# A change to a kernel

A Trainium2 kernel in Tile for eight cores. Each change is traced through the code before it is run; then its result is given, and at the end why.

## The inputs

From the reference program:

~~~python
kernel_name = 'mk_recurrent_d1_jaxref_r8_281d79'
~~~

The reference program's inputs, by name, type and shape, before any split over the cores:

~~~text
L0_attn_x: bfloat16 [16, 256, 128]
L0_attn_Wq: bfloat16 [128, 128]
L0_attn_Aq: bfloat16 [128, 8]
L0_attn_Bq: bfloat16 [8, 128]
L0_attn_Wk: bfloat16 [128, 128]
L0_attn_Ak: bfloat16 [128, 8]
L0_attn_Bk: bfloat16 [8, 128]
L0_attn_Wv: bfloat16 [128, 128]
L0_attn_Av: bfloat16 [128, 8]
L0_attn_Bv: bfloat16 [8, 128]
L0_attn_Wp: bfloat16 [128, 128]
L0_ffn_W1: bfloat16 [8, 128, 512]
L0_ffn_b1: bfloat16 [8, 512]
L0_ffn_W2: bfloat16 [8, 512, 128]
L0_ffn_b2: bfloat16 [8, 128]
L0_ffn_Wr: bfloat16 [128, 8]
L0_ffn_br: bfloat16 [8]
~~~

## The kernel

This version passes the check below.

~~~python
import numpy as np
import ml_dtypes
import concourse.bass as bass
import concourse.tile as tile
from concourse import mybir
from concourse.libnrt import PhysicalAddress, get_dma_mask_from_physical, logical_to_physical_core_id
BF = mybir.dt.bfloat16
F16 = mybir.dt.float16
F32 = mybir.dt.float32
ACTF = mybir.ActivationFunctionType
OP = mybir.AluOpType
AX = mybir.AxisListType
NEG = -1.0e30
MROW = 11
MSC = 64.0
def input_shard_spec():
    return {"L0_attn_x": (("core_a", "core_b", "hbm"), None, None)}
def _bc(ap, axis, n):
    shape = list(ap.shape)
    shape[axis] = n
    return ap.broadcast_to(shape)
def _consts():
    ident = np.eye(128)
    mask = np.where(np.arange(128)[None, :] > np.arange(128)[:, None], NEG, 0.0)
    jt = np.zeros((128, 256))
    for p in range(128):
        if p % 32 in (8, 9, 10):
            jt[p] = np.arange(256)
        if p % 32 == MROW:
            jt[p] = MSC
    start = 2.0 ** (-(2.0 ** (-(4 - 3))))
    slopes = [np.float32(start * start**i) for i in range(16)]
    al = np.zeros((128, 4), np.float32)
    for g in range(4):
        for r in range(4):
            s = np.float32(slopes[4 * g + r])
            for k in range(3):
                part = np.float32(s.astype(ml_dtypes.bfloat16))
                al[32 * r + 8 + k, g] = -part
                s = np.float32(s - part)
    rank = np.tile(8.0 - np.arange(8), (128, 1))
    return (
        np.concatenate([ident, al, rank], axis=1).astype(ml_dtypes.bfloat16),
        np.concatenate([jt, mask, mask.T], axis=1).astype(ml_dtypes.bfloat16),
    )
def kernel(tc, ins, outs):
    nc = tc.nc
    x_d = ins["L0_attn_x"]
    out = outs[0]
    ca_np, cb_np = _consts()
    ca_d = nc.inline_tensor(ca_np, name="ca")
    cb_d = nc.inline_tensor(cb_np, name="cb")
    with (
        tc.sbuf_pool(name="s", bufs=1) as s,
        tc.sbuf_pool(name="w", bufs=2) as w,
        tc.psum_pool(name="pa", bufs=2) as pa,
        tc.psum_pool(name="pf", bufs=2) as pf,
        tc.psum_pool(name="py", bufs=1) as py,
        tc.psum_pool(name="pm", bufs=1) as pm,
    ):
        x = s.tile([128, 2, 2, 128], BF, name="x")
        ca = s.tile([128, 140], BF, name="ca")
        cb = s.tile([128, 512], BF, name="cb")
        la = s.tile([128, 3, 32], BF, name="la")
        lb = s.tile([128, 128], BF, name="lb")
        wqkv = s.tile([128, 3, 128], BF, name="wqkv")
        wp = s.tile([128, 128], BF, name="wp")
        wr = s.tile([128, 8], BF, name="wr")
        br = s.tile([128, 8], BF, name="br")
        b1 = s.tile([8, 512], BF, name="b1")
        b2 = s.tile([8, 128], BF, name="b2")
        w1 = s.tile([128, 8, 512], BF, name="w1")
        w2 = s.tile([128, 8, 4, 128], BF, name="w2")
        nc.vector.memset(la[:], 0.0)
        nc.sync.dma_start(out=x[:], in_=x_d[:, :, :].rearrange("b (p c) d -> p b c d", c=2))
        nc.scalar.dma_start(out=ca[:], in_=ca_d[:, :])
        for i, n in enumerate("qkv"):
            (nc.sync, nc.sync, nc.scalar)[i].dma_start(out=la[:, i, 0:8], in_=ins["L0_attn_A" + n][:, :])
            nc.gpsimd.dma_start(out=lb[32 * i : 32 * i + 8, :], in_=ins["L0_attn_B" + n][:, :])
        for i, n in enumerate("qkv"):
            (nc.scalar, nc.sync, nc.sync)[i].dma_start(out=wqkv[:, i], in_=ins["L0_attn_W" + n][:, :])
        nc.sync.dma_start(out=wr[:], in_=ins["L0_ffn_Wr"][:, :])
        nc.sync.dma_start(out=cb[:], in_=cb_d[:, :])
        nc.gpsimd.dma_start(out=br[:], in_=_bc(ins["L0_ffn_br"][:].unsqueeze(0), 0, 128))
        nc.sync.dma_start(out=b1[:], in_=ins["L0_ffn_b1"][:, :])
        for h in range(2):
            es = slice(4 * h, 4 * h + 4)
            nc.sync.dma_start(out=w1[:, es], in_=ins["L0_ffn_W1"][es].rearrange("e d h -> d e h"))
            nc.sync.dma_start(out=w2[:, es], in_=ins["L0_ffn_W2"][es].rearrange("e (p c) d -> p e c d", c=4))
        nc.sync.dma_start(out=b2[:], in_=ins["L0_ffn_b2"][:, :])
        nc.sync.dma_start(out=wp[:], in_=ins["L0_attn_Wp"][:, :])
        ident = ca[:, 0:128]
        alb = ca[:, 128:132]
        rank = ca[:, 132:140]
        jt = cb[:, 0:256]
        mask2 = _bc(cb[:, 256:384].unsqueeze(1), 1, 2)
        maskT2 = _bc(cb[:, 384:512].unsqueeze(1), 1, 2)
        tiny = s.tile([128, 4], F32, name="tiny")
        mhalf = s.tile([128, 4], F32, name="mhalf")
        wz = s.tile([128, 512], BF, name="wz")
        every = [s.tile([128, 7, 256], BF, name=f"every{b}") for b in range(2)]
        nc.vector.memset(tiny[:], 1.0)
        nc.vector.memset(wz[:], 0.0)
        tiny3 = s.tile([128, 4], F32, name="tiny3")
        nc.scalar.activation(tiny3[:], tiny[:], ACTF.Exp)
        nc.gpsimd.memset(mhalf[:], -0.5)
        psel = s.tile([128, 16, 32], BF, name="psel")
        nc.vector.memset(psel[:], 0.0)
        nc.vector.memset(every[0][:], 0.0)
        nc.vector.memset(every[1][:, 3:7], 0.0)
        nc.gpsimd.memset(every[1][:, 0:3], 0.0)
        ones = s.tile([128, 128], BF, name="ones")
        nc.gpsimd.memset(ones[:], 1.0)
        nc.gpsimd.tensor_copy(psel[:, :, 0:8], ident.rearrange("p (h d) -> p h d", d=8))
        psel = psel[:].rearrange("p h d -> p (h d)")
        pz = py.tile([128, 512], F32, name="pz", tag="y")
        for _ in range(6):
            nc.tensor.matmul(pz[:], wz[:, 0:128], wz[:], start=True, stop=True)
        st = s.tile([128, 4, 6], F32, name="st")
        mv = s.tile([128, 4, 2], F32, name="mv")
        rstd = s.tile([128, 4], F32, name="rstd")
        xn = s.tile([128, 4, 128], F16, name="xn")
        xc = x[:].rearrange("p b c d -> p (b c) d")
        for c in range(4):
            nc.vector.bn_stats(st[:, c], xc[:, c])
        for c in range(4):
            nc.vector.bn_aggr(mv[:, c], st[:, c])
        ve = s.tile([128, 4], F32, name="ve")
        nc.vector.tensor_scalar(ve[:], mv[:, :, 1], 1e-5, None, OP.add)
        nc.gpsimd.tensor_tensor(rstd[:], ve[:], mhalf[:], OP.pow)
        nmr = s.tile([128, 1], F32, name="nmr")
        nc.vector.scalar_tensor_tensor(nmr[:], mv[:, 3:4, 0], -1.0, rstd[:, 3:4], OP.mult, OP.mult)
        nc.scalar.activation(xn[:, 3], xc[:, 3], ACTF.Identity, bias=nmr[:], scale=rstd[:, 3:4])
        for c in range(3):
            nc.vector.tensor_scalar(xn[:, c], xc[:, c], mv[:, c, 0:1], rstd[:, c : c + 1], OP.subtract, OP.mult)
        al = s.tile([128, 4], F32, name="al")
        nc.vector.tensor_copy(al[:], alb)
        aT = s.tile([96, 128], BF, name="aT")
        ps = pf.tile([96, 128], BF, name="paT", tag="f")
        nc.tensor.transpose(ps[:], la[:].rearrange("p n r -> p (n r)"), ident)
        nc.scalar.activation(aT[:], ps[:], ACTF.Copy, scale=2.0)
        xT = s.tile([128, 4, 128], BF, name="xT")
        pt = pf.tile([128, 4, 128], BF, name="pt", tag="f")
        for c in range(4):
            nc.tensor.transpose(pt[:, c], xc[:, c], ident)
        nc.scalar.copy(xT[:], pt[:])
        pab = pa.tile([128, 2, 512], F32, name="pab", tag="a")
        pav = pm.tile([128, 128], F32, name="pav", tag="m")
        for i in range(3):
            dst = pab[:, i, 0:128] if i < 2 else pav[:]
            nc.tensor.matmul(dst, aT[32 * i : 32 * i + 8, :], lb[32 * i : 32 * i + 8, :], start=True, stop=True)
        we = s.tile([128, 3, 128], F16, name="we")
        nc.vector.tensor_tensor(we[:, 0:2], pab[:, :, 0:128], wqkv[:, 0:2], OP.add)
        nc.vector.tensor_tensor(we[:, 2], pav[:], wqkv[:, 2], OP.add)
        xnT = s.tile([128, 2, 256], F16, name="xnT")
        ptn = pm.tile([128, 2, 2, 128], F32, name="ptn", tag="m")
        for c in range(4):
            nc.tensor.matmul(ptn[:, c // 2, c % 2], xn[:, c], ident, start=True, stop=True)
        pw = pa.tile([128, 2, 512], F32, name="pw", tag="a")
        nc.tensor.matmul(pw[:, 0], we[:, 0], psel, start=True, stop=True)
        nc.tensor.matmul(pw[:, 1], we[:, 1], psel, start=True, stop=True)
        pwv = pf.tile([128, 128], F32, name="pwv", tag="f")
        nc.tensor.matmul(pwv[:], we[:, 2], ident, start=True, stop=True)
        wqT = s.tile([128, 512], F16, name="wqT")
        wkT = s.tile([128, 512], F16, name="wkT")
        wvT = s.tile([128, 128], F16, name="wvT")
        nc.scalar.activation(wqT[:], pw[:, 0], ACTF.Copy, scale=1.0 / np.sqrt(8.0))
        nc.scalar.copy(wkT[:], pw[:, 1])
        nc.scalar.copy(wvT[:], pwv[:])
        nc.scalar.copy(xnT[:, 0].rearrange("d (p c) -> d p c", c=2), ptn[:, 0].rearrange("d c p -> d p c"))
        nc.vector.tensor_copy(xnT[:, 1].rearrange("d (p c) -> d p c", c=2), ptn[:, 1].rearrange("d c p -> d p c"))
        xnT2 = xnT[:].rearrange("d b t -> d (b t)")
        qT, kT = [], []
        for g in range(4):
            ps = pa.tile([128, 2, 512], F32, name="pqk", tag="a")
            nc.tensor.matmul(ps[:, 0], wqT[:, g * 128 : g * 128 + 128], xnT2, start=True, stop=True)
            nc.tensor.matmul(ps[:, 1], wkT[:, g * 128 : g * 128 + 128], xnT2, start=True, stop=True)
            qg = s.tile([128, 2, 256], F16, name=f"qT{g}")
            nc.scalar.activation(qg[:].rearrange("p b t -> p (b t)"), ps[:, 0], ACTF.Identity, bias=al[:, g : g + 1])
            kg = s.tile([128, 2, 256], F16, name=f"kT{g}")
            nc.vector.tensor_tensor(
                kg[:], ps[:, 1].rearrange("p (b t) -> p b t", b=2), _bc(jt.unsqueeze(1), 1, 2), OP.add
            )
            qT.append(qg)
            kT.append(kg)
        nm = [s.tile([128, 4, 32], BF, name=f"nm{i}") for i in range(2)]
        mT = [s.tile([128, 128], F16, name=f"mT{i}") for i in range(8)]
        for i in range(2):
            nc.gpsimd.memset(nm[i][:], 0.0)
        prl = pm.tile([128, 5, 8], F32, name="prl", tag="m")
        for c in range(4):
            nc.tensor.matmul(prl[:, c], xT[:, c], wr[:], start=True, stop=True)
        nc.tensor.matmul(prl[:, 4], ones[:], wr[:], start=True, stop=True)
        lg = s.tile([128, 5, 8], F32, name="lg")
        nc.scalar.copy(lg[:], prl[:])
        lgc = s.tile([128, 4, 8], F32, name="lgc")
        nc.gpsimd.tensor_tensor(lgc[:], _bc(mv[:, :, 0:1], 2, 8), _bc(lg[:, 4:5], 1, 4), OP.mult)
        nc.gpsimd.tensor_tensor(lgc[:], lg[:, 0:4], lgc[:], OP.subtract)
        nc.gpsimd.tensor_tensor(lgc[:], lgc[:], _bc(rstd[:].unsqueeze(2), 2, 8), OP.mult)
        nc.gpsimd.tensor_tensor(lgc[:], lgc[:], _bc(br[:].unsqueeze(1), 1, 4), OP.add)
        lmx = s.tile([128, 4], F32, name="lmx")
        nc.vector.tensor_reduce(lmx[:], lgc[:], axis=AX.X, op=OP.max)
        eqm = s.tile([128, 4, 8], F32, name="eqm")
        nc.vector.tensor_tensor(eqm[:], lgc[:], _bc(lmx[:].unsqueeze(2), 2, 8), OP.is_equal)
        nc.gpsimd.tensor_tensor(eqm[:], eqm[:], _bc(rank.unsqueeze(1), 1, 4), OP.mult)
        idx = s.tile([128, 4], BF, name="idx")
        nc.vector.tensor_reduce(idx[:], eqm[:], axis=AX.X, op=OP.max)
        pidx = pm.tile([128, 2, 2, 128], F32, name="pidx", tag="m")
        for c in range(4):
            nc.tensor.matmul(
                pidx[:, c // 2, c % 2], _bc(idx[:, c : c + 1], 1, 128), ident, start=True, stop=True
            )
        idxb = s.tile([128, 2, 256], BF, name="idxb")
        for b in range(2):
            nc.scalar.copy(idxb[:, b].rearrange("d (p c) -> d p c", c=2), pidx[:, b].rearrange("d c p -> d p c"))
        b1T = s.tile([128, 4, 8], F32, name="b1T")
        xm = s.tile([128, 8, 512], BF, name="xm")
        idxb2 = idxb[:].rearrange("d b t -> d (b t)")
        def ffn_bias():
            ps = pf.tile([128, 4, 8], F32, name="pb1", tag="f")
            b1v = b1[:].rearrange("e (p c) -> e p c", c=4)
            for c in range(4):
                nc.tensor.matmul(ps[:, c], b1v[:, :, c], ident[0:8, 0:8], start=True, stop=True)
            nc.scalar.copy(b1T[:], ps[:])
        def ffn_mask(e):
            mk = w.tile([128, 512], BF, name="mk")
            nc.vector.tensor_scalar(mk[:], idxb2, float(8 - e), None, OP.is_equal)
            nc.gpsimd.tensor_tensor(xm[:, e], mk[:], xnT2, OP.mult)
        v1 = s.tile([128, 4, 16, 9], F16, name="v1")
        nc.gpsimd.memset(v1[:], 1.0)
        def vproj():
            ps = pm.tile([128, 4, 128], F32, name="pv", tag="m")
            for c in range(4):
                nc.tensor.matmul(ps[:, c], xnT2[:, c * 128 : c * 128 + 128], wvT[:], start=True, stop=True)
            nc.scalar.copy(v1[:, :, :, 0:8], ps[:].rearrange("p c (h d) -> p c h d", d=8))
        wpT = s.tile([128, 128], BF, name="wpT")
        def wp_prep():
            ps = pf.tile([128, 128], BF, name="pwp", tag="f")
            nc.tensor.transpose(ps[:], wp[:], ident)
            nc.scalar.activation(wpT[:], ps[:], ACTF.Copy, scale=0.5)
        yT = py.tile([128, 512], F32, name="yT", tag="y")
        hq = []
        def ffn_up(n):
            e, c = divmod(n, 4)
            w1v = w1[:, e].rearrange("d (p c) -> d p c", c=4)
            ps = pf.tile([128, 512], F32, name="ph", tag="f")
            nc.tensor.matmul(ps[:], w1v[:, :, c], xm[:, e], start=True, stop=True)
            h = w.tile([128, 512], BF, name="h", bufs=4)
            if n % 5 < 3:
                nc.scalar.activation(h[:], ps[:], ACTF.Relu, bias=b1T[:, c, e : e + 1])
            else:
                nc.vector.tensor_scalar(h[:], ps[:], b1T[:, c, e : e + 1], 0.0, OP.add, OP.max)
            hq.append((e, c, h))
        def ffn_down():
            e, c, h = hq.pop(0)
            nc.tensor.matmul(yT[:], w2[:, e, c], h[:], start=(e == 0 and c == 0), stop=False)
            if e == 7 and c == 3:
                ob = _bc(ones[0:8, 0:1], 1, 512)
                nc.tensor.matmul(yT[:], b2[:], ob, start=False, stop=True)
        mx = [s.tile([128, 4, 4, 3], F32, name=f"mx{b}") for b in range(2)]
        def rows(n):
            b, g, rr = n // 8, (n // 2) % 4, n % 2
            return b, g, rr
        def s1(n):
            b, g, rr = rows(n)
            S = pa.tile([128, 2, 512], F32, name="S", tag="a")
            for k in range(2):
                r = 2 * rr + k
                q = qT[g][32 * r : 32 * r + MROW, b]
                kk = kT[g][32 * r : 32 * r + MROW, b]
                nc.tensor.matmul(S[:, k, 0:128], q[:, 0:128], kk[:, 0:128], start=True, stop=False, skip_group_check=True)
                nc.tensor.matmul(S[:, k, 128:384], q[:, 128:256], kk[:, 0:256], start=False, stop=False, skip_group_check=True)
            return S
        def diag(S, m):
            for k in range(2):
                dg = S[:, k].rearrange("p (n c) -> p n c", c=128)[:, 0:4:2]
                nc.tensor.matmul(dg, ident, m, start=False, stop=True, skip_group_check=True)
        def rowmax(n, S):
            b, g, rr = rows(n)
            diag(S, mask2)
            nc.vector.tensor_reduce(
                mx[b][:, g, 2 * rr : 2 * rr + 2, :],
                S[:, :, 0:384].rearrange("p k (n c) -> p k n c", c=128),
                axis=AX.X,
                op=OP.max,
            )
        def fold(b, g):
            i = 4 * b + g
            t = nm[i % 2]
            nc.vector.tensor_copy(t[:, :, 0], mx[b][:, g, :, 0])
            nc.vector.tensor_tensor(t[:, :, 1], mx[b][:, g, :, 1], mx[b][:, g, :, 2], OP.max)
        def fold_b(b, g):
            i = 4 * b + g
            t = nm[i % 2]
            ps = pf.tile([128, 128], BF, name="pmT", tag="f")
            nc.tensor.transpose(ps[:], t[:].rearrange("p r i -> p (r i)"), ident)
            nc.scalar.activation(mT[i][:], ps[:], ACTF.Copy, scale=-1.0 / MSC)
            for q in range(2):
                nc.sync.dma_start(
                    out=qT[g][MROW : MROW + 97 : 32, b, 128 * q : 128 * q + 128], in_=mT[i][q : q + 97 : 32, :]
                )
        o = s.tile([128, 2, 2, 128], BF, name="o")
        oT = s.tile([128, 2, 256], BF, name="oT")
        pend = {}
        po = {}
        def s2(n):
            b, g, rr = rows(n)
            S = pa.tile([128, 2, 512], F32, name="S", tag="a")
            for k in range(2):
                r = 2 * rr + k
                q = qT[g][32 * r : 32 * r + MROW + 1, b]
                kk = kT[g][32 * r : 32 * r + MROW + 1, b]
                nc.tensor.matmul(S[:, k, 0:256], kk[:, 0:128], q[:, 0:256], start=True, stop=False, skip_group_check=True)
                nc.tensor.matmul(S[:, k, 256:384], kk[:, 128:256], q[:, 128:256], start=False, stop=False, skip_group_check=True)
            return S
        def probs(n, S):
            diag(S, maskT2)
            P = w.tile([128, 2, 384], F16, name="P", bufs=3)
            nc.scalar.activation(P[:], S[:, :, 0:384], ACTF.Exp)
            pend[n] = P
        def pv(n):
            b, g, rr = rows(n)
            P = pend.pop(n)
            if n % 8 == 0:
                po[b] = pm.tile([128, 2, 16, 9], F32, name="po", tag="m")
            p = po[b]
            for k in range(2):
                hh = 4 * g + 2 * rr + k
                nc.tensor.matmul(p[:, 0, hh], P[:, k, 0:128], v1[:, 2 * b, hh], start=True, stop=True, skip_group_check=True)
                nc.tensor.matmul(p[:, 1, hh], P[:, k, 128:256], v1[:, 2 * b, hh], start=True, stop=False, skip_group_check=True)
                nc.tensor.matmul(p[:, 1, hh], P[:, k, 256:384], v1[:, 2 * b + 1, hh], start=False, stop=True, skip_group_check=True)
        def norm(b):
            p = po[b]
            rc = w.tile([128, 2, 16], F32, name="rc")
            nc.vector.reciprocal(rc[:], p[:, :, :, 8])
            nc.vector.tensor_tensor(
                o[:, b].rearrange("p q (h d) -> p q h d", d=8), p[:, :, :, 0:8], _bc(rc[:].unsqueeze(3), 3, 8), OP.mult
            )
        def norm_b(b):
            pt = pf.tile([128, 2, 128], BF, name="poT", tag="f")
            for qb in range(2):
                nc.tensor.transpose(pt[:, qb], o[:, b, qb], ident)
            nc.vector.tensor_copy(oT[:, b], pt[:].rearrange("d q t -> d (q t)"))
        th = s.tile([128, 512], F32, name="th")
        gT = s.tile([128, 2, 256], BF, name="gT")
        gt = s.tile([128, 2, 2, 128], BF, name="gt")
        def gate():
            nc.scalar.activation(th[:], yT[:], ACTF.Tanh, scale=0.5)
            nc.vector.scalar_tensor_tensor(gT[:].rearrange("d b t -> d (b t)"), th[:], 1.0, yT[:], OP.add, OP.mult)
        def gate_b():
            pt = pf.tile([128, 2, 2, 128], BF, name="pgt", tag="f")
            for b in range(2):
                gv = gT[:, b].rearrange("d (p c) -> d p c", c=2)
                for c in range(2):
                    nc.tensor.transpose(pt[:, b, c], gv[:, :, c], ident)
            nc.vector.tensor_copy(gt[:], pt[:])
        res = s.tile([128, 2, 2, 128], BF, name="res")
        def final(b):
            ps = pf.tile([128, 2, 128], F32, name="pao", tag="f")
            ov = oT[:, b].rearrange("d (p c) -> d p c", c=2)
            for c in range(2):
                nc.tensor.matmul(ps[:, c], ov[:, :, c], wpT[:], start=True, stop=True)
            t = w.tile([128, 2, 128], F32, name="t")
            nc.vector.tensor_tensor(t[:], ps[:], gt[:, b], OP.mult)
            nc.vector.tensor_tensor(res[:, b], t[:], x[:, b], OP.add)
        def send(cc, b):
            for arm in tc.SwitchCoreId([mybir.EngineType.Pool], n=256):
                base = arm.logical - arm.logical % 8
                rank_ = arm.logical % 8
                phys0 = logical_to_physical_core_id(base, arm.node_id_4) % 128
                if rank_ == 0:
                    inc = 0
                    for r in range(1, 8):
                        ph = logical_to_physical_core_id(base + r, arm.node_id_4) % 128
                        inc += bin(get_dma_mask_from_physical(ph, phys0)).count("1")
                    if b == 0:
                        cc.wait_entry_barrier(synchronizes=[e[:] for e in every])
                    cc.wait_inc(cc.sems[b], inc, acquire=[every[b][:]])
                else:
                    me = int(arm) % 128
                    pa0 = PhysicalAddress.from_phys(phys0)
                    cc.remote_dma(
                        every[b][:, rank_ - 1],
                        res[:, b].rearrange("p c d -> p (c d)"),
                        remote_sem=cc.sems[b],
                        pid=pa0.pnc,
                        routing_id=pa0.rid,
                        dma_engine_mask=get_dma_mask_from_physical(me, phys0),
                    )
        SK = 5
        N = 16
        st_ = {"f": 0}
        ffn_bias()
        def up(k):
            for _ in range(k):
                if st_["f"] < 32:
                    ffn_up(st_["f"])
                    st_["f"] += 1
        def down(keep):
            while len(hq) > keep:
                ffn_down()
        with tc.collective(replica_groups=[list(range(8))], shared_outs=[e[:] for e in every], sems=2) as cc:
            with tc.manual_schedule(engines={mybir.EngineType.PE, mybir.EngineType.Pool}):
                for e in range(8):
                    ffn_mask(e)
                for i in range(N + SK + 1):
                    j = i - SK
                    Sa = s1(i) if i < N else None
                    Sb = s2(j) if 0 <= j < N else None
                    if Sa is not None:
                        rowmax(i, Sa)
                        if i % 2 == 1:
                            fold(i // 8, (i // 2) % 4)
                    if Sb is not None:
                        probs(j, Sb)
                    if i == 0:
                        vproj()
                    if i >= 2:
                        up(1)
                        down(2)
                        up(1)
                    if i <= N and i >= 2 and i % 2 == 0:
                        fold_b((i - 2) // 8, ((i - 2) // 2) % 4)
                    if j - 1 >= 0:
                        pv(j - 1)
                        if j - 1 == 7:
                            norm(0)
                        if j - 1 == 8:
                            norm_b(0)
                    down(2)
                    if 2 <= i < SK + 2:
                        up(1)
                        down(2)
                    if st_["f"] == 32:
                        down(0)
                    if i == 2:
                        wp_prep()
                    if i == 16:
                        gate()
                    if i == 17:
                        gate_b()
                        final(0)
                norm(1)
                norm_b(1)
                final(1)
            for b in range(2):
                send(cc, b)
        orow = out[:, :, :].rearrange("b (p c) d -> p b (c d)", c=2)
        nc.sync.dma_start(out=orow[:, 0:1], in_=res[:, 0:1].rearrange("p b c d -> p b (c d)"))
        nc.sync.dma_start(out=orow[:, 2:16:2], in_=every[0][:])
        nc.scalar.dma_start(out=orow[:, 1:2], in_=res[:, 1:2].rearrange("p b c d -> p b (c d)"))
        nc.scalar.dma_start(out=orow[:, 3:9:2], in_=every[1][:, 0:3])
        nc.sync.dma_start(out=orow[:, 9:16:2], in_=every[1][:, 3:7])
~~~

## The check

Each version is built for the chip and then run in the instruction-level simulator with its race detector on. The run must end, and the outputs must be finite and agree with the reference within bounds. A version can fail by a data race, a semaphore race, a deadlock, NaN or inf, wrong values, a read of memory that it has not written, or a refusal by the build. The simulator fills memory that was never written with NaN and refuses most reads of bytes that still belong to an earlier tile. Tile gives a tile its slot at its first write; tiles of one tag take their slots in the order in which the code first writes them, while other ready work may be reordered; a deadlock over slots is found when the kernel is built.

## Change 1, to the kernel above

~~~diff
--- before.py
+++ after.py
@@ -113,121 +113,132 @@
         nc.gpsimd.memset(ones[:], 1.0)
         nc.gpsimd.tensor_copy(psel[:, :, 0:8], ident.rearrange("p (h d) -> p h d", d=8))
         psel = psel[:].rearrange("p h d -> p (h d)")
-        pz = py.tile([128, 512], F32, name="pz", tag="y")
-        for _ in range(6):
-            nc.tensor.matmul(pz[:], wz[:, 0:128], wz[:], start=True, stop=True)
-        st = s.tile([128, 4, 6], F32, name="st")
-        mv = s.tile([128, 4, 2], F32, name="mv")
-        rstd = s.tile([128, 4], F32, name="rstd")
-        xn = s.tile([128, 4, 128], F16, name="xn")
-        xc = x[:].rearrange("p b c d -> p (b c) d")
-        for c in range(4):
-            nc.vector.bn_stats(st[:, c], xc[:, c])
-        for c in range(4):
-            nc.vector.bn_aggr(mv[:, c], st[:, c])
-        ve = s.tile([128, 4], F32, name="ve")
-        nc.vector.tensor_scalar(ve[:], mv[:, :, 1], 1e-5, None, OP.add)
-        nc.gpsimd.tensor_tensor(rstd[:], ve[:], mhalf[:], OP.pow)
-        nmr = s.tile([128, 1], F32, name="nmr")
-        nc.vector.scalar_tensor_tensor(nmr[:], mv[:, 3:4, 0], -1.0, rstd[:, 3:4], OP.mult, OP.mult)
-        nc.scalar.activation(xn[:, 3], xc[:, 3], ACTF.Identity, bias=nmr[:], scale=rstd[:, 3:4])
-        for c in range(3):
-            nc.vector.tensor_scalar(xn[:, c], xc[:, c], mv[:, c, 0:1], rstd[:, c : c + 1], OP.subtract, OP.mult)
-        al = s.tile([128, 4], F32, name="al")
-        nc.vector.tensor_copy(al[:], alb)
-        aT = s.tile([96, 128], BF, name="aT")
-        ps = pf.tile([96, 128], BF, name="paT", tag="f")
-        nc.tensor.transpose(ps[:], la[:].rearrange("p n r -> p (n r)"), ident)
-        nc.scalar.activation(aT[:], ps[:], ACTF.Copy, scale=2.0)
-        xT = s.tile([128, 4, 128], BF, name="xT")
-        pt = pf.tile([128, 4, 128], BF, name="pt", tag="f")
-        for c in range(4):
-            nc.tensor.transpose(pt[:, c], xc[:, c], ident)
-        nc.scalar.copy(xT[:], pt[:])
-        pab = pa.tile([128, 2, 512], F32, name="pab", tag="a")
-        pav = pm.tile([128, 128], F32, name="pav", tag="m")
-        for i in range(3):
-            dst = pab[:, i, 0:128] if i < 2 else pav[:]
-            nc.tensor.matmul(dst, aT[32 * i : 32 * i + 8, :], lb[32 * i : 32 * i + 8, :], start=True, stop=True)
-        we = s.tile([128, 3, 128], F16, name="we")
-        nc.vector.tensor_tensor(we[:, 0:2], pab[:, :, 0:128], wqkv[:, 0:2], OP.add)
-        nc.vector.tensor_tensor(we[:, 2], pav[:], wqkv[:, 2], OP.add)
-        xnT = s.tile([128, 2, 256], F16, name="xnT")
-        ptn = pm.tile([128, 2, 2, 128], F32, name="ptn", tag="m")
-        for c in range(4):
-            nc.tensor.matmul(ptn[:, c // 2, c % 2], xn[:, c], ident, start=True, stop=True)
-        pw = pa.tile([128, 2, 512], F32, name="pw", tag="a")
-        nc.tensor.matmul(pw[:, 0], we[:, 0], psel, start=True, stop=True)
-        nc.tensor.matmul(pw[:, 1], we[:, 1], psel, start=True, stop=True)
-        pwv = pf.tile([128, 128], F32, name="pwv", tag="f")
-        nc.tensor.matmul(pwv[:], we[:, 2], ident, start=True, stop=True)
-        wqT = s.tile([128, 512], F16, name="wqT")
-        wkT = s.tile([128, 512], F16, name="wkT")
-        wvT = s.tile([128, 128], F16, name="wvT")
-        nc.scalar.activation(wqT[:], pw[:, 0], ACTF.Copy, scale=1.0 / np.sqrt(8.0))
-        nc.scalar.copy(wkT[:], pw[:, 1])
-        nc.scalar.copy(wvT[:], pwv[:])
-        nc.scalar.copy(xnT[:, 0].rearrange("d (p c) -> d p c", c=2), ptn[:, 0].rearrange("d c p -> d p c"))
-        nc.vector.tensor_copy(xnT[:, 1].rearrange("d (p c) -> d p c", c=2), ptn[:, 1].rearrange("d c p -> d p c"))
-        xnT2 = xnT[:].rearrange("d b t -> d (b t)")
-        qT, kT = [], []
-        for g in range(4):
-            ps = pa.tile([128, 2, 512], F32, name="pqk", tag="a")
-            nc.tensor.matmul(ps[:, 0], wqT[:, g * 128 : g * 128 + 128], xnT2, start=True, stop=True)
-            nc.tensor.matmul(ps[:, 1], wkT[:, g * 128 : g * 128 + 128], xnT2, start=True, stop=True)
-            qg = s.tile([128, 2, 256], F16, name=f"qT{g}")
-            nc.scalar.activation(qg[:].rearrange("p b t -> p (b t)"), ps[:, 0], ACTF.Identity, bias=al[:, g : g + 1])
-            kg = s.tile([128, 2, 256], F16, name=f"kT{g}")
-            nc.vector.tensor_tensor(
-                kg[:], ps[:, 1].rearrange("p (b t) -> p b t", b=2), _bc(jt.unsqueeze(1), 1, 2), OP.add
-            )
-            qT.append(qg)
-            kT.append(kg)
         nm = [s.tile([128, 4, 32], BF, name=f"nm{i}") for i in range(2)]
         mT = [s.tile([128, 128], F16, name=f"mT{i}") for i in range(8)]
         for i in range(2):
             nc.gpsimd.memset(nm[i][:], 0.0)
-        prl = pm.tile([128, 5, 8], F32, name="prl", tag="m")
-        for c in range(4):
-            nc.tensor.matmul(prl[:, c], xT[:, c], wr[:], start=True, stop=True)
-        nc.tensor.matmul(prl[:, 4], ones[:], wr[:], start=True, stop=True)
+        v1 = s.tile([128, 4, 16, 9], F16, name="v1")
+        pz = py.tile([128, 512], F32, name="pz", tag="y")
+        for _ in range(7):
+            nc.tensor.matmul(pz[:], wz[:, 0:128], wz[:], start=True, stop=True)
+        al = s.tile([128, 4], F32, name="al")
+        st = s.tile([128, 4, 6], F32, name="st")
+        mv = s.tile([128, 4, 2], F32, name="mv")
+        ve = s.tile([128, 4], F32, name="ve")
+        rstd = s.tile([128, 4], F32, name="rstd")
+        nmr = s.tile([128, 1], F32, name="nmr")
+        xn = s.tile([128, 4, 128], F16, name="xn")
+        xc = x[:].rearrange("p b c d -> p (b c) d")
+        aT = s.tile([96, 128], BF, name="aT")
+        xT = s.tile([128, 4, 128], BF, name="xT")
+        we = s.tile([128, 3, 128], F16, name="we")
+        wqT = s.tile([128, 512], F16, name="wqT")
+        wkT = s.tile([128, 512], F16, name="wkT")
+        wvT = s.tile([128, 128], F16, name="wvT")
+        xnT = s.tile([128, 2, 256], F16, name="xnT")
+        xnT2 = xnT[:].rearrange("d b t -> d (b t)")
         lg = s.tile([128, 5, 8], F32, name="lg")
-        nc.scalar.copy(lg[:], prl[:])
         lgc = s.tile([128, 4, 8], F32, name="lgc")
-        nc.gpsimd.tensor_tensor(lgc[:], _bc(mv[:, :, 0:1], 2, 8), _bc(lg[:, 4:5], 1, 4), OP.mult)
-        nc.gpsimd.tensor_tensor(lgc[:], lg[:, 0:4], lgc[:], OP.subtract)
-        nc.gpsimd.tensor_tensor(lgc[:], lgc[:], _bc(rstd[:].unsqueeze(2), 2, 8), OP.mult)
-        nc.gpsimd.tensor_tensor(lgc[:], lgc[:], _bc(br[:].unsqueeze(1), 1, 4), OP.add)
         lmx = s.tile([128, 4], F32, name="lmx")
-        nc.vector.tensor_reduce(lmx[:], lgc[:], axis=AX.X, op=OP.max)
         eqm = s.tile([128, 4, 8], F32, name="eqm")
-        nc.vector.tensor_tensor(eqm[:], lgc[:], _bc(lmx[:].unsqueeze(2), 2, 8), OP.is_equal)
-        nc.gpsimd.tensor_tensor(eqm[:], eqm[:], _bc(rank.unsqueeze(1), 1, 4), OP.mult)
         idx = s.tile([128, 4], BF, name="idx")
-        nc.vector.tensor_reduce(idx[:], eqm[:], axis=AX.X, op=OP.max)
-        pidx = pm.tile([128, 2, 2, 128], F32, name="pidx", tag="m")
-        for c in range(4):
-            nc.tensor.matmul(
-                pidx[:, c // 2, c % 2], _bc(idx[:, c : c + 1], 1, 128), ident, start=True, stop=True
+        idxb = s.tile([128, 2, 256], BF, name="idxb")
+        b1T = s.tile([128, 4, 8], F32, name="b1T")
+        qT = [s.tile([128, 2, 256], F16, name=f"qT{g}") for g in range(4)]
+        kT = [s.tile([128, 2, 256], F16, name=f"kT{g}") for g in range(4)]
+        with tc.manual_schedule(
+            engines={mybir.EngineType.PE, mybir.EngineType.DVE, mybir.EngineType.Activation, mybir.EngineType.Pool}
+        ):
+            for c in range(4):
+                nc.vector.bn_stats(st[:, c], xc[:, c])
+            for c in range(4):
+                nc.vector.bn_aggr(mv[:, c], st[:, c])
+            nc.vector.tensor_scalar(ve[:], mv[:, :, 1], 1e-5, None, OP.add)
+            nc.gpsimd.tensor_tensor(rstd[:], ve[:], mhalf[:], OP.pow)
+            nc.vector.tensor_copy(al[:], alb)
+            paT = pf.tile([96, 128], BF, name="paT", tag="f")
+            nc.tensor.transpose(paT[:], la[:].rearrange("p n r -> p (n r)"), ident)
+            nc.scalar.activation(aT[:], paT[:], ACTF.Copy, scale=2.0)
+            pt = pf.tile([128, 4, 128], BF, name="pt", tag="f")
+            for c in range(4):
+                nc.tensor.transpose(pt[:, c], xc[:, c], ident)
+            nc.scalar.copy(xT[:], pt[:])
+            pab = pa.tile([128, 2, 512], F32, name="pab", tag="a")
+            pav = pm.tile([128, 128], F32, name="pav", tag="m")
+            for i in range(3):
+                dst = pab[:, i, 0:128] if i < 2 else pav[:]
+                nc.tensor.matmul(dst, aT[32 * i : 32 * i + 8, :], lb[32 * i : 32 * i + 8, :], start=True, stop=True)
+            nc.vector.tensor_tensor(we[:, 0:2], pab[:, :, 0:128], wqkv[:, 0:2], OP.add)
+            pwq = pf.tile([128, 512], F32, name="pwq", tag="f")
+            nc.tensor.matmul(pwq[:], we[:, 0], psel, start=True, stop=True)
+            pwk = pf.tile([128, 512], F32, name="pwk", tag="f")
+            nc.tensor.matmul(pwk[:], we[:, 1], psel, start=True, stop=True)
+            prl = pa.tile([128, 2, 512], F32, name="prl", tag="a")
+            rl = prl[:, 0, 0:40].rearrange("p (n e) -> p n e", e=8)
+            for c in range(4):
+                nc.tensor.matmul(rl[:, c], xT[:, c], wr[:], start=True, stop=True)
+            nc.tensor.matmul(rl[:, 4], ones[:], wr[:], start=True, stop=True)
+            nc.vector.scalar_tensor_tensor(nmr[:], mv[:, 3:4, 0], -1.0, rstd[:, 3:4], OP.mult, OP.mult)
+            nc.scalar.activation(xn[:, 3], xc[:, 3], ACTF.Identity, bias=nmr[:], scale=rstd[:, 3:4])
+            for c in range(3):
+                nc.vector.tensor_scalar(xn[:, c], xc[:, c], mv[:, c, 0:1], rstd[:, c : c + 1], OP.subtract, OP.mult)
+            nc.vector.tensor_tensor(we[:, 2], pav[:], wqkv[:, 2], OP.add)
+            ptn0 = py.tile([128, 2, 128], F32, name="ptn0", tag="y")
+            ptn1 = pm.tile([128, 2, 128], F32, name="ptn1", tag="m")
+            for c in range(2):
+                nc.tensor.matmul(ptn0[:, c], xn[:, c], ident, start=True, stop=True)
+            nc.tensor.matmul(ptn1[:, 1], xn[:, 3], ident, start=True, stop=True)
+            nc.tensor.matmul(ptn1[:, 0], xn[:, 2], ident, start=True, stop=True)
+            nc.scalar.activation(wqT[:], pwq[:], ACTF.Copy, scale=1.0 / np.sqrt(8.0))
+            nc.vector.tensor_copy(wkT[:], pwk[:])
+            nc.scalar.copy(xnT[:, 0].rearrange("d (p c) -> d p c", c=2), ptn0[:].rearrange("d c p -> d p c"))
+            nc.vector.tensor_copy(xnT[:, 1].rearrange("d (p c) -> d p c", c=2), ptn1[:].rearrange("d c p -> d p c"))
+            nc.scalar.copy(lg[:], rl)
+            nc.gpsimd.tensor_tensor(lgc[:], _bc(mv[:, :, 0:1], 2, 8), _bc(lg[:, 4:5], 1, 4), OP.mult)
+            nc.gpsimd.tensor_tensor(lgc[:], lg[:, 0:4], lgc[:], OP.subtract)
+            nc.gpsimd.tensor_tensor(lgc[:], lgc[:], _bc(rstd[:].unsqueeze(2), 2, 8), OP.mult)
+            nc.gpsimd.tensor_tensor(lgc[:], lgc[:], _bc(br[:].unsqueeze(1), 1, 4), OP.add)
+            nc.gpsimd.memset(v1[:], 1.0)
+            def qk(g):
+                pool, tag = ((pf, "f"), (pf, "f")) if g % 2 == 0 else ((py, "y"), (pm, "m")), None
+                (p0, t0), (p1, t1) = pool
+                pq = p0.tile([128, 512], F32, name="pq", tag=t0)
+                pk = p1.tile([128, 512], F32, name="pk", tag=t1)
+                nc.tensor.matmul(pq[:], wqT[:, g * 128 : g * 128 + 128], xnT2, start=True, stop=True)
+                nc.tensor.matmul(pk[:], wkT[:, g * 128 : g * 128 + 128], xnT2, start=True, stop=True)
+                nc.scalar.activation(
+                    qT[g][:].rearrange("p b t -> p (b t)"), pq[:], ACTF.Identity, bias=al[:, g : g + 1]
+                )
+                nc.vector.tensor_tensor(
+                    kT[g][:], pk[:].rearrange("p (b t) -> p b t", b=2), _bc(jt.unsqueeze(1), 1, 2), OP.add
+                )
+            qk(0)
+            nc.vector.tensor_reduce(lmx[:], lgc[:], axis=AX.X, op=OP.max)
+            nc.vector.tensor_tensor(eqm[:], lgc[:], _bc(lmx[:].unsqueeze(2), 2, 8), OP.is_equal)
+            nc.gpsimd.tensor_tensor(eqm[:], eqm[:], _bc(rank.unsqueeze(1), 1, 4), OP.mult)
+            qk(1)
+            nc.vector.tensor_reduce(idx[:], eqm[:], axis=AX.X, op=OP.max)
+            pwv = pa.tile([128, 2, 512], F32, name="pwv", tag="a")
+            nc.tensor.matmul(pwv[:, 0, 0:128], we[:, 2], ident, start=True, stop=True)
+            b1v = b1[:].rearrange("e (p c) -> e p c", c=4)
+            for c in range(4):
+                nc.tensor.matmul(pwv[:, 1, 8 * c : 8 * c + 8], b1v[:, :, c], ident[0:8, 0:8], start=True, stop=True)
+            nc.scalar.copy(wvT[:], pwv[:, 0, 0:128])
+            nc.scalar.copy(b1T[:].rearrange("p c e -> p (c e)"), pwv[:, 1, 0:32])
+            pidx = pf.tile([128, 2, 2, 128], F32, name="pidx", tag="f")
+            for c in range(4):
+                nc.tensor.matmul(
+                    pidx[:, c // 2, c % 2], _bc(idx[:, c : c + 1], 1, 128), ident, start=True, stop=True
+                )
+            nc.scalar.copy(
+                idxb[:].rearrange("d b (p c) -> d b c p", c=2), pidx[:]
             )
-        idxb = s.tile([128, 2, 256], BF, name="idxb")
-        for b in range(2):
-            nc.scalar.copy(idxb[:, b].rearrange("d (p c) -> d p c", c=2), pidx[:, b].rearrange("d c p -> d p c"))
-        b1T = s.tile([128, 4, 8], F32, name="b1T")
         xm = s.tile([128, 8, 512], BF, name="xm")
         idxb2 = idxb[:].rearrange("d b t -> d (b t)")
-        def ffn_bias():
-            ps = pf.tile([128, 4, 8], F32, name="pb1", tag="f")
-            b1v = b1[:].rearrange("e (p c) -> e p c", c=4)
-            for c in range(4):
-                nc.tensor.matmul(ps[:, c], b1v[:, :, c], ident[0:8, 0:8], start=True, stop=True)
-            nc.scalar.copy(b1T[:], ps[:])
         def ffn_mask(e):
             mk = w.tile([128, 512], BF, name="mk")
             nc.vector.tensor_scalar(mk[:], idxb2, float(8 - e), None, OP.is_equal)
             nc.gpsimd.tensor_tensor(xm[:, e], mk[:], xnT2, OP.mult)
-        v1 = s.tile([128, 4, 16, 9], F16, name="v1")
-        nc.gpsimd.memset(v1[:], 1.0)
         def vproj():
             ps = pm.tile([128, 4, 128], F32, name="pv", tag="m")
             for c in range(4):
@@ -390,7 +401,6 @@
         SK = 5
         N = 16
         st_ = {"f": 0}
-        ffn_bias()
         def up(k):
             for _ in range(k):
                 if st_["f"] < 32:
@@ -405,6 +415,8 @@
                     ffn_mask(e)
                 for i in range(N + SK + 1):
                     j = i - SK
+                    if i in (2, 4):
+                        qk(i // 2 + 1)
                     Sa = s1(i) if i < N else None
                     Sb = s2(j) if 0 <= j < N else None
                     if Sa is not None:
~~~

### Trace

1. The hunks in order.
   - Hunk 1: `nm`, `mT`, `v1` and the small SBUF tiles are declared earlier, and the warm-up loop goes from 6 to 7 matmuls on `pz` (tag "y").
   - The prologue sits in a `tc.manual_schedule` over PE, DVE, Activation and Pool. `pw` splits into `pwq` and `pwk` (tag "f"), `prl` and `pwv` move to tag "a", and `pidx` moves to "f".
   - `ptn` splits into `ptn0` (py, "y") and `ptn1` (pm, "m"). The four-pass qk loop becomes `qk(g)`, called there for g = 0 and 1. `ffn_bias` folds into bank 1 of `pwv`.
   - Hunk 2: the call `ffn_bias()` goes.
   - Hunk 3: in the main loop, `if i in (2, 4): qk(i // 2 + 1)` comes before `s1(i)`.

2. PSUM space. `pa` holds two slots of `[128, 2, 512]` F32, 4096 bytes or two banks each, so 4 banks. `pf` holds 2, `py` 1 and `pm` 1. The total is 8, which the Trainium skill's PSUM page gives as the whole memory. Every new tile fits its tag: `pq` and `pk` take 2048 bytes, `ptn0` 1024, `pidx` 2048. There is no growth.

3. Prologue, tag "f", two slots. The first writes come in the order `paT`, `pt`, `pwq`, `pwk`, `pq`(0), `pk`(0), `pidx`.
   - `pwq` needs the release of `paT`, read by the ACT copy to `aT`, issued earlier. `pwk` needs the release of `pt`, read by `nc.scalar.copy(xT[:], pt[:])`, also earlier.
   - `pq`(0) follows the ACT read of `pwq`, and `pk`(0) follows `nc.vector.tensor_copy(wkT[:], pwk[:])`. `pidx` follows the ACT read of `pq`(0).
   - Each reader stands before the new writer, so there is no cycle.

4. Prologue, tags "a", "m" and "y".
   - "a": `pab`, `prl`, then `pwv`, which needs the DVE add into `we[:, 0:2]`, written earlier.
   - "m": `pav`, then `ptn1`, which needs `nc.vector.tensor_tensor(we[:, 2], pav[:], ...)`. That line stands before `ptn1`, and on DVE it follows only `xn` work that needs `rstd`. `pk`(1) follows the DVE read of `ptn1`.
   - "y": `pz`, which nobody reads, then `ptn0`, then `pq`(1) after the ACT copy into `xnT[:, 0]`.
   - Cross-engine order: ACT runs `aT`, `xT`, `xn[3]`, `wqT`, `xnT[0]`, `lg`, `qT[0]`, `qT[1]`, `wvT`, `b1T`, `idxb`. DVE runs its stats before `al`, `we`, `nmr` and `xn`. Pool's `pow` needs only `ve` and `mhalf`. No engine waits for a line that sits behind its own wait.

5. Operands and shapes. `idxb[:].rearrange("d b (p c) -> d b c p", c=2)` is `[128, 2, 2, 128]`, equal to `pidx[:]`, and stores token 2p + c from chunk c, as before. `b1T` read as `p (c e)` has 32 columns, and the matmuls fill `8 * c : 8 * c + 8` for c = 0..3, so all 32 are written. The view `rl` covers 40 columns as 5 by 8, all written. Pool takes only SBUF operands, `lgc`, `lg`, `mv`, `eqm` and `v1` among them. These close.

6. Shared banks. `pwv` bank 0 takes the V transpose and bank 1 the four bias matmuls. All are single matmuls with start and stop. The PSUM page says a first matmul clears bits over the bank, not data, so earlier columns keep their values, and nothing accumulates on them. The same goes for `rl` in bank 0 of `prl`.

7. Which heads need which `qk`? `rows(n)` gives g = (n // 2) % 4. `s1(0)` to `s1(3)` read g = 0 and 1, written in the prologue. `s1(4)` reads g = 2, written by `qk(2)` at i = 2. `s1(6)` reads g = 3, written by `qk(3)` at i = 4. `s2(j)` starts at i = 5 with g = 0, and reaches g = 3 with j = 6 at i = 11. The data arrive in time in code order. `fold_b` writes row `MROW` of `qT[g]` after its `qk`: g = 2 at i = 8 (i - 2 = 6, 6 // 2 = 3 gives g = 3, and i = 6 gives g = 2). So no row is overwritten by a late `qk`.

   The parenthesis "g = 2 at i = 8" is wrong: i = 6 gives g = 2 and i = 8 gives g = 3. Both still follow the `qk` at i = 2 and i = 4, so the conclusion stands.

8. Which slots do the late calls take? The line `pool, tag = (...) if g % 2 == 0 else ((py, "y"), (pm, "m")), None` binds the conditional to `pool` and None to `tag`. So g = 2 takes two "f" slots, and g = 3 takes "y" for `pq` and "m" for `pk`. "f" at i = 2: `pidx` was read by the `idxb` copy and `pk`(0) by the `kT[0]` add, both earlier. This closes.

9. "m" at i = 4: the previous tenant is `pv`, from `vproj()` at i = 0, read by the ACT copy into `v1`. The next tenant is `po`, first written by `pv(0)` when j - 1 = 0, i = 6. So `pk`(3) fits between them.

10. "y" at i = 4: is the single slot free? Its other tenant is `yT = py.tile([128, 512], F32, name="yT", tag="y")`, placed at its first write, in `ffn_down`. Counting at i = 2:
    - `up(1)` makes `hq` 1 long, and `down(2)` pops none.
    - `up(1)` makes it 2, and the later `down(2)` pops none.
    - `if 2 <= i < SK + 2:` runs `up(1)`, which makes it 3, and `down(2)` pops one.

    That pop issues the matmul into `yT[:]` with `start=(e == 0 and c == 0)`. So `yT` takes the "y" slot at i = 2, after `qk(2)`, and two iterations before `qk(3)`.

11. When does `yT` leave? Its readers are the two lines of `gate()`, called at i = 16, after the last `ffn_down` (e = 7, c = 3, with `stop=True`). Those matmuls are on PE.

    At i = 4, `qk(3)` issues `nc.tensor.matmul(pq[:], ...)` into a new tile of tag "y" with `bufs=1`. It must wait for `yT` to be released.

    The main loop is under `tc.manual_schedule(engines={PE, Pool})`, so PE keeps code order, and every remaining `ffn_down` stands behind that matmul. The `pq`(3) matmul waits for `gate`, `gate` waits for the last `ffn_down`, and that waits on the PE queue behind `pq`(3). The cycle holds on every schedule.

12. Could the order in the tag let `pq`(3) go first? Tiles of one tag are first written in code order, and step 10 puts `yT` first. Before the change all four qk tiles used tag "a" and were written ahead of the loop, so no late tenant of "y" existed.

13. The remaining change. `send`, `norm` and `final` are untouched, and `b1T` is written before the first `ffn_up`. Nothing there precedes the cycle.

14. Weighing. Steps 2 to 9 found no fault in space, operands, data order or the other tags. The only fault is the "y" slot: `qk(3)` asks for the one `py` buffer while `yT` is accumulating. It is certain, and a slot cycle is found at build time. The forecast is a deadlock reported by the build.

Verdict before the run: it deadlocks (chance of passing: 3 in 100).

### Result

The version deadlocked.

~~~text
concourse.bass_interp.DeadlockException: Deadlock detected!
Tile pq_430 (needed by I-432, InstMatmult from kernel.py::207) is waiting for a slot of tag 'y' of pool 'py' (bufs=1); all of that tag's slots are held by yT_308.
If the tiles on a line above must be live at the same time, raise bufs= for their tag or give some of them another tag.
Core 0, ins I-433, InstMatmult from kernel.py::208 deadlocked waiting for instruction I-432, InstMatmult from kernel.py::207 to start in instruction I-433
Core 0, ins I-434, InstActivation from kernel.py::209 deadlocked waiting for instruction I-432, InstMatmult from kernel.py::207 to complete in instruction I-434
Core 0, ins I-435, InstTensorTensor from kernel.py::212 deadlocked waiting for instruction I-433, InstMatmult from kernel.py::208 to complete in instruction I-435
Core 0, ins I-437, InstMatmult from kernel.py::282 deadlocked waiting for instruction I-433, InstMatmult from kernel.py::208 to start in instruction I-437
Core 0, ins I-438, InstMatmult from kernel.py::283 deadlocked waiting for instruction I-437, InstMatmult from kernel.py::282 to start in instruction I-438
Core 0, ins I-439, InstMatmult from kernel.py::282 deadlocked waiting for instruction I-438, InstMatmult from kernel.py::283 to start in instruction I-439
Core 0, ins I-439, InstMatmult from kernel.py::282 deadlocked waiting for instruction I-437, InstMatmult from kernel.py::282 to start in instruction I-439
Core 0, ins I-440, InstMatmult from kernel.py::283 deadlocked waiting for instruction I-438, InstMatmult from kernel.py::283 to start in instruction I-440
Core 0, ins I-440, InstMatmult from kernel.py::283 deadlocked waiting for instruction I-437, InstMatmult from kernel.py::282 to start in instruction I-440
Core 0, ins I-440, InstMatmult from kernel.py::283 deadlocked waiting for instruction I-439, InstMatmult from concourse/kern
~~~

## Trying a fix

Steps 10 and 11 found it: the message's `pq_430` is the `pq` of `qk(3)`, `yT_308` holds the only slot of tag 'y', and I-432 at line 207 is the PE matmul ahead of the remaining `ffn_down` matmuls. Only `qk(1)` may borrow "y", before `yT`.

~~~diff
--- before.py
+++ after.py
@@ -201,5 +201,5 @@
             nc.gpsimd.memset(v1[:], 1.0)
             def qk(g):
-                pool, tag = ((pf, "f"), (pf, "f")) if g % 2 == 0 else ((py, "y"), (pm, "m")), None
+                pool, tag = ((pf, "f"), (pf, "f")) if g != 1 else ((py, "y"), (pm, "m")), None
                 (p0, t0), (p1, t1) = pool
                 pq = p0.tile([128, 512], F32, name="pq", tag=t0)
~~~

`qk(3)` now takes two "f" slots, so nothing asks for "y" after `yT`. At i = 4 the two previous "f" tiles are `ph` tiles from i = 3. Their readers need `h` slots, and at most 3 of 4 are queued, with the releasing `ffn_down` matmuls already issued. PSUM stays at 8 banks. The remaining risk is a second fault hidden by the build failure, in the reordered prologue; steps 3 to 6 found none. Chance of passing: 87 in 100.

The patched version passed the check.

The run bears the cause out, and the tags hold as the patched version uses them. It did not try `pk` of `qk(3)` in "m", since the patch moved that tile as well; the patched version was not run on a chip. The patch cures the fault and keeps both late calls. It gives up `qk(3)`'s places in "y" and "m": its tiles now share "f" with `ph` and `pmT`. "Only `qk(1)` may borrow "y"" is too strict: `qk(3)` could too, before `yT` at i = 2. Step 9 had left "m" free for `pk`.

## Why change 1 failed

The deciding rule is that a tile takes its slot at its first write and holds it until its last use, and the check finds slot deadlocks when the kernel is built. With `bufs=1`, a later tenant of "y" must wait for `gate()`'s reads of `yT`. Those reads need the remaining `ffn_down` matmuls, which the manual schedule keeps behind the `pq` matmul of `qk(3)` on PE, so the waits close a cycle. Before the change, `pz` was the tag's sole other tenant, written ahead of the loop, so nothing asked for the slot after `yT`.

On a chip. The build stops while the instructions are being ordered, so no program exists and nothing reaches a chip.

The trace in hindsight. Steps 10 and 11 decided it and hold. Step 7's "g = 2 at i = 8" was false and was corrected in the same step: g = 2 at i = 6. Step 4's "on DVE it follows only `xn` work that needs `rstd`" was false too: the add into `we[:, 2]` also stands behind the add into `we[:, 0:2]`, which waits for `pab`. No cycle comes of it, since the matmuls into `pab` need only `aT` and `lb`. Step 12's "all four qk tiles used tag "a" and were written ahead of the loop" holds in the first kernel. The deadlock alone did not settle steps 3 to 6; the patched version, which leaves those prologue lines as they were, passed.

To carry over. When a late call borrows a one-buffer tag, find the first write of the tag's long-lived tile by counting the queue through the loop, and check that the borrower comes before it or after its last reader, in the order that a manual schedule fixes.
